# A change to a kernel

A Trainium2 kernel in Tile. Each change is traced through the code before it is run; then its result is given, and at the end why.

## The inputs

From the reference program:

~~~python
kernel_name = 'mk_conv_seq_d4_conv_nhwc128_d1afa3'
~~~

The reference program's inputs, by name, type and shape:

~~~text
x: float32 [4, 64, 64, 128]
L0_conv_qkv_w: float32 [128, 384]
L0_conv_qkv_b: float32 [384]
L0_conv_proj_w: float32 [128, 128]
L0_conv_proj_b: float32 [128]
L0_conv_rpb: float32 [4, 13, 13]
L0_conv_g1_w: float32 [128, 64]
L0_conv_g1_b: float32 [64]
L0_conv_g2_w: float32 [64, 1]
L0_conv_g2_b: float32 [1]
L1_conv_gn_scale: float32 [128]
L1_conv_gn_bias: float32 [128]
L1_conv_wq: float32 [128, 128]
L1_conv_bq: float32 [128]
L1_conv_wk: float32 [128, 128]
L1_conv_bk: float32 [128]
L1_conv_wv: float32 [128, 128]
L1_conv_bv: float32 [128]
L1_conv_wo: float32 [128, 128]
L1_conv_bo: float32 [128]
L2_conv_W_left: float32 [128, 128]
L2_conv_b_left: float32 [128]
L2_conv_W_right: float32 [128, 128]
L2_conv_b_right: float32 [128]
L2_conv_W_gate: float32 [128, 128]
L2_conv_b_gate: float32 [128]
L2_conv_W_eq: float32 [128, 128]
L2_conv_b_eq: float32 [128]
L2_conv_W_out: float32 [128, 128]
L2_conv_b_out: float32 [128]
L2_conv_ln_scale: float32 [128]
L2_conv_ln_bias: float32 [128]
L3_conv_Win: float32 [128, 512]
L3_conv_conv_w: float32 [256, 1, 3, 3]
L3_conv_conv_b: float32 [256]
L3_conv_Wxproj: float32 [256, 10]
L3_conv_dt_weight: float32 [4, 256, 8]
L3_conv_A_log: float32 [1024, 1]
L3_conv_D_param: float32 [1024]
L3_conv_dt_bias: float32 [1024]
L3_conv_gamma: float32 [256]
L3_conv_beta: float32 [256]
L3_conv_Wout: float32 [256, 128]
~~~

## The kernel

This version passes the check below. Parts that the changes do not touch are left out, as marked.

~~~python
from contextlib import ExitStack
import concourse.bass as bass
import concourse.tile as tile
from concourse import mybir
from concourse.masks import make_identity
from concourse._compat import with_exitstack
F32 = mybir.dt.float32
AF = mybir.ActivationFunctionType
ALU = mybir.AluOpType
AX = mybir.AxisListType
PSUM = bass.MemoryType.PSUM
DRAM = bass.MemoryType.DRAM
P = 128
B, H, W, C = 4, 64, 64, 128
L = H * W
NT = L // P
BR, BC = 8, 16
CH = 512
NCH = L // CH
HEADS, HD, KS = 4, 32, 7
NEG = -1.0e30
GH = 64
DI = 256
RANK = 8
NDBL = RANK + 2
MA = {}
MB = {}
COL = {}
ROW = {}
def _layout(into, parts):
    at = 0
    for name, n in parts:
        into[name] = (at, at + n)
        at += n
    return at
NMA = _layout(MA, [("qkv", 384), ("proj", 128), ("g1", GH), ("wq", 128), ("wk", 128), ("right", 128), ("gate", 128),
                   ("out", 128), ("group", 128), ("wv", 128), ("wo", 128), ("left", 128), ("eq", 128), ("cmask", 64)])
NMB = _layout(MB, [("win", 512), ("wout", 256), ("wx", 2 * NDBL)])
NCOL = _layout(COL, [("bq0", 1), ("bk0", 1), ("g1b", 1), ("g2w", 1), ("gn_s", 1), ("gn_b", 1), ("bq", 1), ("bk", 1),
                     ("b_left", 1), ("b_right", 1), ("b_gate", 1), ("b_eq", 1), ("ln_s", 1), ("ln_b", 1),
                     ("conv_b", 2), ("a_log", 8), ("d", 8), ("dt_b", 8), ("gamma", 2), ("beta", 2)])
NROW = _layout(ROW, [("bv0", 128), ("proj_b", 128), ("b_out", 128), ("g2b", 1), ("bv", 128), ("bo", 128)])
RC = CH // W
SC = 2 * CH
class Early:
    pass
def region(n, dy, dx):
    return max(0, -dy - RC * n), min(RC, H - dy - RC * n), max(0, -dx), min(W, W - dx)
@with_exitstack
def conv_seq(ctx, tc, x, mata, matb, cols, rows, rpb, dtw, convw, sel, out):
# ... lines 51 to 53 left out
    dram = ctx.enter_context(tc.tile_pool(name="dram", bufs=1, space=DRAM))
    const = ctx.enter_context(tc.tile_pool(name="const", bufs=1))
    x3_d = [dram.tile([P, L], F32, name=f"x3_d{b}") for b in range(B)]
    def stored(name):
        return [[dram.tile([P, L], F32, name=f"{name}{b}_{f}") for f in range(2)] for b in range(B)]
    ub_d, zf_d = stored("ub_d"), stored("zf_d")
    dbl_d = [dram.tile([NDBL, L], F32, name=f"dbl_d{b}") for b in range(B)]
    ct_d = [dram.tile([1, L], F32, name=f"ct_d{b}") for b in range(B)]
    gw_d, bw_d = dram.tile([P, 2, C], F32, name="gw_d"), dram.tile([P, C], F32, name="bw_d")
    y_d = [
        [
            [[dram.tile([P, SC], F32, name=f"y{t}_{b}{f}{n}") for n in range(L // SC)] for f in range(2)]
# ... lines 66 to 69 left out
    ident = const.tile([P, P], F32, name="ident")
    make_identity(nc, ident)
    col = const.tile([P, NCOL], F32, name="col")
    nc.sync.dma_start(col, cols)
    def cl(name, i=0, n=1, p=P):
        a = COL[name][0] + i
        return col[0:p, a:a + n]
    dt = const.tile([P, DI], F32, name="dt")
    nc.sync.dma_start(dt, dtw)
    na = const.tile([P, 2 * B], F32, name="na")
    nc.scalar.activation(na, cl("a_log", n=2 * B), AF.Exp)
    nc.vector.tensor_scalar(na, na, -1.0, None, ALU.mult)
    big = ctx.enter_context(tc.tile_pool(name="big", bufs=1))
    def ring(shape, name):
        return big.tile(shape, F32, name=name, tag="ring", bufs=5)
# ... lines 85 to 90 left out
):
    nc = tc.nc
    wp = ctx.enter_context(tc.tile_pool(name="wa", bufs=1))
    tmp = ctx.enter_context(tc.tile_pool(name="tmp", bufs=2))
    sml = ctx.enter_context(tc.tile_pool(name="sml", bufs=3))
    psp = ctx.enter_context(tc.tile_pool(name="psA", bufs=1, space=PSUM))
    def ps_s(shape, name):
        return psp.tile(shape, F32, name=name, tag="s", bufs=4)
    def ps_t(shape, name):
        return psp.tile(shape, F32, name=name, tag="t", bufs=2)
    def ps_o(shape, name):
        return psp.tile(shape, F32, name=name, tag="o", bufs=2)
    nma, nrow = MA["wv"][0], ROW["bv"][0]
    ma = wp.tile([P, nma], F32, name="ma")
    nc.sync.dma_start(ma, mata[:, 0:nma])
    row = wp.tile([P, nrow], F32, name="row")
# ... lines 107 to 110 left out
    def m(name, p=P):
        a, e = MA[name]
        return ma[0:p, a:e] if e <= nma else once[0:p, a - nma:e - nma]
    def rw(name, tiles=None):
        a, e = ROW[name]
        r = row[:, a:e] if e <= nrow else once[:, NMA - nma + a - nrow:NMA - nma + e - nrow]
        return r if tiles is None else r.unsqueeze(1).to_broadcast([P, tiles, r.shape[-1]])
    def load_x(b, xt=None, tiles=(0, NT)):
        if xt is None:
            xt = ring([P, NT, C], f"x_{b}")
        src = xf[b].rearrange("(r w) c -> r w c", w=W)
        for j in range(*tiles):
            r, c = BR * (j // 4), BC * (j % 4)
            nc.sync.dma_start(xt[:, j, :], src[r:r + BR, c:c + BC, :])
        return xt
    x_next = load_x(0, tiles=(0, 8))
    cols_of = (19, 22, 19)
    t_d = [dram.tile([BC, HEADS, 2 * KS - 1, n], F32, name=f"t_d{k}") for k, n in enumerate(cols_of)]
    queues = [nc.sync, nc.gpsimd]
    def dma(dst, src):
        queues.reverse()
        return queues[0].dma_start(dst, src)
    neg = tmp.tile([4 * BC, (2 * KS - 1) * 22], F32, name="neg", tag="c512", bufs=9)
# ... lines 134 to 148 left out
    win = wp.tile([P, 2 * DI], F32, name="win")
    nc.sync.dma_start(win, matb[:, MB["win"][0]:MB["win"][1]])
    wx = wp.tile([P, 2, HD], F32, name="wx")
    nc.gpsimd.memset(wx, 0.0)
    cc = wp.tile([P, 2, 9], F32, name="cc0")
# ... lines 154 to 157 left out
    kept_row = wp.tile([P, 2, W], F32, name="kept_row")
    w_le = wp.tile([P, P], F32, name="w_le")
    nc.vector.tensor_tensor(w_le, m("left"), m("eq"), ALU.add)
    b_le = wp.tile([P, 1], F32, name="b_le")
    nc.vector.tensor_tensor(b_le, cl("b_left"), cl("b_eq"), ALU.add)
    b_rs = wp.tile([P, 1], F32, name="b_rs")
    nc.vector.tensor_scalar(b_rs, cl("b_right"), float(W), None, ALU.mult)
    ng2b = wp.tile([P, 1], F32, name="ng2b")
    nc.vector.tensor_scalar(ng2b, rw("g2b"), -1.0, None, ALU.mult)
    sbq0 = wp.tile([P, 1], F32, name="sbq0")
    nc.vector.tensor_scalar(sbq0, cl("bq0"), HD ** -0.5, None, ALU.mult)
    ones = wp.tile([P, P], F32, name="ones")
    nc.vector.memset(ones, 1.0)
    wv_t = tmp.tile([P, P], F32, name="wv_t", tag="c512", bufs=9)
    wvo = wp.tile([P, P], F32, name="wvo")
    vrow = wp.tile([P, C], F32, name="vrow")
    bqk = wp.tile([P, 2], F32, name="bqk")
    spread = tmp.tile([P, 2, P], F32, name="spread", tag="c512", bufs=9)
# ... lines 176 to 193 left out
    def transpose_tiles(src, j0, dst, evac):
        pt = ps_t([P, 4, P], "pt")
        for k in range(4):
            nc.tensor.transpose(pt[:, k, :], src[:, j0 + k, :], ident)
        evac(dst, pt.rearrange("p k t -> p (k t)"))
    def reach(at, n, size):
        first = min(max(at - KS // 2, 0), size - KS)
        return first, min(max(at + n - 1 - KS // 2, 0), size - KS) + KS - first
    def edge(at, n, size):
        return 0 if at == 0 else 2 if at + n == size else 1
    def in_blocks(t, n=4):
        return t.rearrange("p (r b c) -> p r b c", b=n, c=BC)
    v_d = [dram.tile([L, C], F32, name=f"v_d{b}") for b in range(B)]
    edge_d = {}
    def fill_bias(dst, rv, cv, at):
        nk, d = cols_of[cv], dst.rearrange("p (h k) -> p h k", h=HEADS)
        src = t_d[cv].rearrange("q h d k -> q h (d k)")
        first = reach(at, BR, H)[0]
        for qr in range(BR):
            start = reach(at + qr, 1, H)[0]
            to, fr = start - first, start - (at + qr) + KS - 1
            dma(d[BC * qr:BC * qr + BC, :, to * nk:(to + KS) * nk], src[:, :, fr * nk:(fr + KS) * nk])
    def edge_bias(rv):
        t = wp.tile([P, HEADS * 11 * 60], F32, name="be", tag="be")
        if rv in edge_d:
            nc.sync.dma_start(t, edge_d[rv])
        else:
# ... lines 221 to 226 left out
            edge_d[rv] = dram.tile([P, HEADS * 11 * 60], F32, name=f"edge_d{rv}")
            nc.sync.dma_start(edge_d[rv], t)
        return t
    def bias_tiles():
        return [wp.tile([P, HEADS * 14 * n], F32, name=f"bias_m{k}", tag=f"bm{k}") for k, n in enumerate(cols_of)]
    bias_m = bias_tiles()
    bias_d = [dram.tile([P, HEADS * 14 * n], F32, name=f"bias_d{k}") for k, n in enumerate(cols_of)]
# ... lines 234 to 241 left out
    def layer_0(b, xt, edge_t):
        qT = big.tile([P, NT, P], F32, name=f"qT0_{b}", tag="qT")
        kT = big.tile([P, H, W], F32, name=f"kT0_{b}", tag="kT")
        vs = big.tile([P, 30, C], F32, name=f"v0_{b}", tag="v")
        hT = ring([P, L], f"hT_{b}")
        st = sml.tile([P, NCH, 6], F32, name="st1", tag="st1", bufs=1)
        gate = sml.tile([P, NT], F32, name="gate", tag="gate", bufs=2)
        q0, k0, v0 = (MA["qkv"][0] + C * k for k in range(3))
        def pin(ins):
            return tc.keep_in_program_order(ins)
        part_of = {}
        def take_in(n, part):
# ... lines 254 to 257 left out
            if part == 0:
# ... lines 259 to 261 left out
                x = part_of[n] = tmp.tile([P, CH], F32, name="xT", tag="xT", bufs=4)
# ... lines 263 to 276 left out
            elif part == 2:
# ... lines 278 to 281 left out
                vt = tmp.tile([P, 4, C], F32, name="vt", tag="c512", bufs=9)
                pin(nc.vector.tensor_tensor(vt, pv, rw("bv0", 4), ALU.add))
                nc.sync.dma_start(v_d[b][CH * n:CH * n + CH, :].rearrange("(k p) c -> p k c", p=P), vt)
            else:
# ... lines 286 to 288 left out
                g1 = tmp.tile([GH, 4, P], F32, name="g1", tag="g1")
# ... lines 290 to 293 left out
        def gate_of(n):
            g1 = part_of.pop(n)
            pg2 = ps_o([P, 4], "pg2")
            for k in range(4):
                pin(nc.tensor.matmul(pg2[:, k:k + 1], lhsT=g1[:, k, :], rhs=cl("g2w", p=GH), start=True, stop=True))
            g = gate[:, 4 * n:4 * n + 4]
            pin(nc.scalar.activation(g, pg2, AF.Exp, bias=ng2b, scale=-1.0))
            pin(nc.vector.tensor_scalar(g, g, 1.0, None, ALU.add))
            pin(nc.vector.reciprocal(g, g))
        def hand_on(n):
            pt = ps_t([P, 4, P], "pt")
            for k in range(4):
                pin(nc.tensor.transpose(pt[:, k, :], xt[:, 4 * n + k, :], ident))
            h = hT[:, bass.ts(n, CH)]
            pin(nc.scalar.copy(h, pt.rearrange("p k t -> p (k t)")))
            pin(nc.vector.bn_stats(st[:, n, :], h))
        def bias_in(i):
            gb = tmp.tile([P, C], F32, name="gb", tag="gb")
            nc.gpsimd.tensor_scalar(gb, rw("proj_b"), gate[:, i:i + 1], 1.0, ALU.mult, ALU.mult)
            nc.gpsimd.tensor_tensor(xt[:, i, :], xt[:, i, :], gb, ALU.add)
        trios, blocks, edges = {}, {}, {0: edge_t}
        def score(i):
# ... lines 316 to 338 left out
            mx = sml.tile([P, HEADS], F32, name="mx0", tag="mx0", bufs=4)
# ... lines 340 to 354 left out
        def soften(i, heads):
            k = blocks[i]
            if heads[0] == 0:
                k.sm = sml.tile([P, HEADS], F32, name="sm0", tag="sm0", bufs=4)
            for h in heads:
                pin(nc.scalar.activation(
                    k.pr[:, h], k.pr[:, h], AF.Exp, bias=k.mx[:, h:h + 1], accum_out=k.sm[:, h:h + 1]
                ))
        def normalise(i):
            k = blocks[i]
            pin(nc.vector.reciprocal(k.sm, k.sm))
            for h in range(HEADS):
                nc.gpsimd.tensor_scalar(k.pr[:, h], k.pr[:, h], k.sm[:, h:h + 1], 1.0, ALU.mult, ALU.mult)
            k.prT = []
        def by_key(i, g, evac):
            k = blocks[i]
            if g < len(k.tiles):
                at, n, _ = k.tiles[g]
                pt = ps_t([P, HEADS, P], "pt0")
                for h in range(HEADS):
                    pin(nc.tensor.transpose(pt[0:n, h, :], k.pr[:, h, at:at + n], ident))
                prT = tmp.tile([P, HEADS, P], F32, name="prT0", tag="c512", bufs=9)
                pin(evac(prT[0:n], pt[0:n]))
                k.prT.append(prT)
        def value(i):
            k = blocks[i]
            po = ps_o([P, P], "po0")
            for g, (at, n, slot) in enumerate(k.tiles):
                for h in range(HEADS):
                    hp = slice(HD * h, HD * h + HD)
                    pin(nc.tensor.matmul(
                        po[hp, :], lhsT=vs[0:n, slot, hp], rhs=k.prT[g][0:n, h, :],
                        start=(g == 0), stop=(g == len(k.tiles) - 1),
                    ))
            k.oT = tmp.tile([P, P], F32, name="oT0", tag="oT")
            pin(nc.scalar.copy(k.oT, po))
        def project(i):
            k = blocks.pop(i)
            pp = ps_o([P, C], "pp0")
            pin(nc.tensor.matmul(pp, lhsT=k.oT, rhs=m("proj"), start=True, stop=True))
            pin(nc.vector.scalar_tensor_tensor(xt[:, i, :], pp, gate[:, i:i + 1], xt[:, i, :], ALU.mult, ALU.add))
# ... lines 396 to 423 left out
    def layer_1(b, xt, hT, st, between):
        mv = sml.tile([P, 2], F32, name="mv1", tag="mv1", bufs=1)
# ... lines 426 to 428 left out
        gm = sml.tile([P, 1], F32, name="gm", tag="gm", bufs=1)
        nc.vector.tensor_copy(gm, pm)
        dv = sml.tile([P, 1], F32, name="dv", tag="dv", bufs=1)
        nc.vector.tensor_tensor(dv, mv[:, 0:1], gm, ALU.subtract)
        vv = sml.tile([P, 1], F32, name="vv", tag="vv", bufs=1)
# ... lines 434 to 436 left out
        sd = sml.tile([P, 1], F32, name="sd", tag="sd", bufs=1)
        nc.vector.tensor_scalar(sd, pvar, 1e-6, None, ALU.add)
        nc.scalar.activation(sd, sd, AF.Sqrt)
        ga = sml.tile([P, 1], F32, name="ga", tag="ga", bufs=1)
        nc.vector.reciprocal(ga, sd)
        nc.vector.tensor_tensor(ga, ga, cl("gn_s"), ALU.mult)
        qT = big.tile([P, L], F32, name=f"qT1_{b}", tag="qT")
        kT = big.tile([P, L], F32, name=f"kT1_{b}", tag="kT")
        v = big.tile([P, NT, C + 1], F32, name=f"v1_{b}", tag="v")
# ... lines 446 to 461 left out
        G = 4
        class Block:
            pass
        def start(i):
            k = Block()
            k.st = ring([P, NT, P], "st")
            k.mx = tmp.tile([P, 2 * G, P], F32, name="mx1", tag="mx1")
            return k
        def score(i, k, g):
            ps = ps_s([P, G, P], "sc1")
            for r in range(G):
                nc.tensor.matmul(
                    ps[:, r, :], lhsT=kT[:, bass.ts(G * g + r, P)], rhs=qT[:, bass.ts(i, P)], start=True, stop=True
                )
            nc.scalar.copy(k.st[:, G * g:G * g + G, :], ps)
            if g == 3:
                nc.vector.tensor_tensor(k.mx, k.st[:, 0:8, :], k.st[:, 8:16, :], ALU.max)
            elif g in (5, 7):
                nc.vector.tensor_tensor(k.mx, k.mx, k.st[:, 4 * g - 4:4 * g + 4, :], ALU.max)
        def fold(k):
            mx = k.mx
            for n in (4, 2, 1):
                nc.vector.tensor_tensor(mx[:, 0:n, :], mx[:, 0:n, :], mx[:, n:2 * n, :], ALU.max)
        def soften(k):
# ... lines 486 to 488 left out
            nm = sml.tile([P, 1], F32, name="nm1", tag="nm1")
            nc.vector.tensor_reduce(nm, pt, AX.X, ALU.max, negate=True)
            dm = tmp.tile([P, P], F32, name="dm1", tag="dm1")
# ... lines 492 to 498 left out
        def value(k, g):
            if g == 0:
                k.po = ps_o([P, C + 1], "po1")
            for j in range(G * g, G * g + G):
                nc.tensor.matmul(k.po, lhsT=k.st[:, j, :], rhs=v[:, j, :], start=(j == 0), stop=(j == NT - 1))
        def finish(i, k):
            ri = sml.tile([P, 1], F32, name="ri1", tag="ri1")
            nc.vector.reciprocal(ri, k.po[:, C:C + 1])
            nc.vector.scalar_tensor_tensor(xt[:, i, :], k.po[:, 0:C], ri, xt[:, i, :], ALU.mult, ALU.add)
        blocks = {}
        for i in range(NT + 2):
# ... lines 510 to 522 left out
            between(i)
    def by_block(t, order):
        return t.rearrange("p (b r c) -> p " + order, b=4, c=BC)
    eps = wp.tile([P, 1], F32, name="eps2")
    nc.vector.memset(eps, 1e-5)
    fresh = {}
    def layer_2(b, xt):
        kept = {}
        def turn(n):
            xT = tmp.tile([P, CH], F32, name="x2T", tag="c512", bufs=9)
            transpose_tiles(xt, 4 * n, xT, nc.scalar.copy)
            rs = sml.tile([P, CH // W], F32, name="rs", tag="rs")
            nc.vector.tensor_reduce(rs, by_block(xT, "r b c"), AX.XY, ALU.add)
            kept[n] = xT, rs
        def mix(n):
# ... lines 538 to 540 left out
            rt = sml.tile([P, CH // W], F32, name="rt", tag="rt")
            nc.vector.tensor_scalar(rt, pr, b_rs, None, ALU.add)
            pg = ps_s([P, CH], "pg2")
            nc.tensor.matmul(pg, lhsT=m("gate"), rhs=xT, start=True, stop=True)
            sg = tmp.tile([P, CH], F32, name="sg", tag="c512", bufs=9)
# ... lines 546 to 548 left out
            o1 = tmp.tile([P, CH], F32, name="o1", tag="c512", bufs=9)
# ... lines 550 to 556 left out
        def add(n):
# ... lines 558 to 563 left out
            mv = sml.tile([P, 4, 2], F32, name="mv2", tag="mv2")
            for k in range(4):
                st = sml.tile([P, 6], F32, name="st2", tag="st2")
                nc.vector.bn_stats(st, xt[:, 4 * n + k, :])
                nc.vector.bn_aggr(mv[:, k, :], st)
            rd = sml.tile([P, 4], F32, name="rd2", tag="rd2")
# ... lines 570 to 572 left out
        def norm(n):
# ... lines 574 to 578 left out
            if stays:
                x3 = fresh[n] = tmp.tile([P, CH], F32, name="x3k", tag="g1")
            else:
                x3 = tmp.tile([P, CH], F32, name="x3", tag="c512", bufs=9)
# ... lines 583 to 591 left out
    def by_image_rows(t):
        return t.rearrange("p (i j) -> p i j", j=W)
    def front(b):
        xh = wp.tile([P, 2, 2, RC + 2, W], F32, name="xh", tag="be")
        accs = [wp.tile([P, 2, CH], F32, name=f"acc{k}", tag=f"bm{2 * k}") for k in range(2)]
        u0 = wp.tile([P, 2, CH], F32, name="u0", tag="bm1")
        x_of, parts_of, sums, u_of = {}, [], {}, {}
        def at_end(i, n):
            return i == B - 1 and n >= 4
        def by_product(i, n):
            return n == 3 or at_end(i, n)
        def load(i, n):
            if at_end(i, n):
                x_of[i, n] = fresh.pop(n)
                return
            x = x_of[i, n] = tmp.tile([P, CH], F32, name="xc", tag="g1")
            nc.sync.dma_start(x, x3_d[i][:, bass.ts(n, CH)])
        def project(i, n):
            me = n & 1
            for f in range(2):
                pi = ps_s([P, CH], "pi")
                nc.tensor.matmul(pi, lhsT=win[:, P * f:P * f + P], rhs=x_of[i, n], start=True, stop=True)
                nc.scalar.copy(xh[:, me, f, 1:RC + 1, :], by_image_rows(pi))
            if n == 4 and i < b:
                nc.gpsimd.tensor_copy(xh[:, me, :, 0, :], kept_row)
            elif n > 0:
                nc.gpsimd.tensor_copy(xh[:, me, :, 0, :], xh[:, 1 - me, :, RC, :])
                nc.gpsimd.tensor_copy(xh[:, 1 - me, :, RC + 1, :], xh[:, me, :, 1, :])
        def project_row(i, n):
            me = n & 1
            x = tmp.tile([P, W], F32, name="xr", tag="oT")
            nc.sync.dma_start(x, x3_d[i][:, CH * n:CH * n + W])
            pi = ps_t([P, 2, W], "pr3")
            for f in range(2):
                nc.tensor.matmul(pi[:, f, :], lhsT=win[:, P * f:P * f + P], rhs=x, start=True, stop=True)
            nc.scalar.copy(xh[:, 1 - me, :, RC + 1, :], pi)
            nc.gpsimd.tensor_copy(kept_row, xh[:, 1 - me, :, RC, :])
        def silu(i, n, to, of):
            ins = nc.scalar.activation(to, of, AF.Silu)
            if not at_end(i, n):
                tc.keep_in_program_order(ins)
        def gate(i, n):
            x = x_of.pop((i, n))
            for f in range(2):
                pz = ps_s([P, CH], "pz")
                nc.tensor.matmul(pz, lhsT=win[:, DI + P * f:DI + P * f + P], rhs=x, start=True, stop=True)
                zf = tmp.tile([P, CH], F32, name="zf", tag="c512", bufs=9)
                silu(i, n, zf, pz)
                nc.sync.dma_start(zf_d[i][f][:, bass.ts(n, CH)], zf)
        def tap(n, f, dy, dx):
            r0, r1, c0, c1 = region(n, dy, dx)
            t = 3 * (dy + 1) + dx + 1
            acc = by_image_rows(accs[n & 1][:, f, :])[:, r0:r1, c0:c1]
            return acc, xh[:, n & 1, f, 1 + r0 + dy:1 + r1 + dy, c0 + dx:c1 + dx], cc[:, f, t:t + 1]
        def begin(n, f):
            acc, x, c = tap(n, f, 0, 0)
            nc.scalar.activation(acc, x, AF.Identity, bias=cl("conv_b", f), scale=c)
        def taps(i, n):
            v = (1, 0) if n < NCH - 1 else (-1, 0)
            gp, ve = [v, (-1, 1), (1, -1), (1, 1)], [(-v[0], 0), (0, -1), (0, 1), (-1, -1)]
            return (gp[:2], ve + gp[2:]) if (i, n) == (B - 1, NCH - 1) else (gp, ve)
        def multiply(i, n, f, which):
            for k in which:
                dy, dx = taps(i, n)[0][k]
                acc, x, c = tap(n, f, dy, dx)
                if k == 0:
                    sums[n, f] = tmp.tile([P, CH], F32, name="gsum", tag="c512", bufs=9)
                    nc.scalar.activation(by_image_rows(sums[n, f]), x, AF.Copy, scale=c)
                else:
                    p = tmp.tile([P, CH], F32, name="tp", tag="xT", bufs=4)
                    p = by_image_rows(p)[:, 0:acc.shape[1], 0:acc.shape[2]]
                    nc.scalar.activation(p, x, AF.Copy, scale=c)
                    parts_of.append((i, n, f, k, p))
        def add_parts():
            for i, n, f, k, p in parts_of:
                of = taps(i, n)[0]
                r0, r1, c0, c1 = region(n, *of[k])
                a = by_image_rows(sums[n, f])[:, r0:r1, c0:c1]
                nc.gpsimd.tensor_tensor(a, a, p, ALU.add)
                if k == len(of) - 1:
                    acc = accs[n & 1][:, f, :]
                    nc.gpsimd.tensor_tensor(acc, acc, sums.pop((n, f)), ALU.add)
            parts_of.clear()
        def add_taps(i, n, f):
            for dy, dx in taps(i, n)[1]:
                acc, x, c = tap(n, f, dy, dx)
                nc.vector.scalar_tensor_tensor(acc, x, c, acc, ALU.mult, ALU.add)
        def diagonals():
            dg = x_of["dg"] = ring([P, 2, 9, P], "dg")
            for f in range(2):
                for t in range(9):
                    nc.gpsimd.tensor_scalar(dg[:, f, t, :], ident, cc[:, f, t:t + 1], None, ALU.mult)
        def convolve_by_pe(i, n, f):
            ps = ps_o([P, CH], "pc3")
            sums.setdefault(n, []).append(ps)
            order = [(0, 0)] + [(dy, dx) for dy in (-1, 0, 1) for dx in (-1, 0, 1) if (dy, dx) != (0, 0)]
            for k, (dy, dx) in enumerate(order):
                r0, r1, c0, c1 = region(n, dy, dx)
                nc.tensor.matmul(
                    by_image_rows(ps)[:, r0:r1, c0:c1], lhsT=x_of["dg"][:, f, 3 * (dy + 1) + dx + 1, :],
                    rhs=xh[:, n & 1, f, 1 + r0 + dy:1 + r1 + dy, c0 + dx:c1 + dx], start=(k == 0), stop=(k == 8),
                )
        def activate(i, n, apart=False):
            if apart:
                u_of[i, n] = [tmp.tile([P, CH], F32, name="u1", tag="c512", bufs=9) for _ in range(2)]
                for f in range(2):
                    if (i, n) in ((B - 1, 5), (B - 1, 6)):
                        nc.scalar.activation(u_of[i, n][f], sums[n][f], AF.Silu, bias=cl("conv_b", f))
                    else:
                        silu(i, n, u_of[i, n][f], accs[n & 1][:, f, :])
            else:
                u_of[i, n] = [u0[:, f, :] for f in range(2)]
                silu(i, n, u0, accs[n & 1])
        def sum_of(i, n, f, b):
            at = L - CH * (n + 1) if i & 1 else CH * n
            return y_d[(i ^ b) >> 1][b][f][at // SC][:, at % SC:at % SC + CH]
        def load_du(i, n):
            for f in range(2):
                z = x_of[i, n, "z", f] = tmp.tile([P, CH], F32, name="du", tag="c512", bufs=9)
                nc.sync.dma_start(z, sum_of(i, n, f, i - 1))
        def lower(i, n):
            lo, hi = CH * n, CH * n + CH
            u = u_of[i, n]
            pd = ps_t([P, P], "pd")
            for f in range(2):
                for g in range(4):
                    nc.tensor.matmul(
                        pd[HD * g:HD * g + HD, :], lhsT=wx[:, f, :], rhs=u[f][:, bass.ts(g, P)],
                        start=(f == 0), stop=(f == 1),
                    )
            dq = tmp.tile([P, P], F32, name="dq", tag="gb")
            nc.scalar.copy(dq, pd)
            for g in range(4):
                nc.sync.dma_start(dbl_d[i][:, lo + P * g:lo + P * g + P], dq[HD * g:HD * g + NDBL, :])
            if by_product(i, n):
                pb = ps_s([P, CH], "pb3")
                for g in range(4):
                    r = HD * g + RANK
                    nc.tensor.matmul(
                        pb[:, bass.ts(g, P)], lhsT=ident[:, r:r + 1].to_broadcast([P, P]), rhs=dq, start=True, stop=True
                    )
            else:
                bb = x_of[i, n, "b"] = tmp.tile([P, CH], F32, name="bb0", tag="c512", bufs=9)
                nc.sync.dma_start(bb, dbl_d[i][RANK:RANK + 1, lo:hi][0].partition_broadcast(P))
            for f in range(2):
                if i & 1:
                    du = x_of.pop((i, n, "z", f))
                    nc.vector.scalar_tensor_tensor(du, u[f][:, ::-1], cl("d", 2 * i + f), du, ALU.mult, ALU.add)
                    for b2 in range(B):
                        nc.sync.dma_start(sum_of(i, n, f, b2), du)
                else:
                    du = tmp.tile([P, CH], F32, name="du", tag="c512", bufs=9)
                    nc.scalar.activation(du, u[f], AF.Copy, scale=cl("d", 2 * i + f))
                    nc.sync.dma_start(sum_of(i, n, f, i), du)
            if by_product(i, n):
                times_b(i, n, pb, nc.vector)
        def times_b(i, n, bb, engine):
            for f, u in enumerate(u_of.pop((i, n))):
                engine.tensor_tensor(u, u, bb, ALU.mult)
                nc.sync.dma_start(ub_d[i][f][:, bass.ts(n, CH)], u)
        def turn_c(i, part):
            if part == 0:
                ct = x_of["c"] = tmp.tile([W, 2, W], F32, name="ct", tag="gb")
                nc.sync.dma_start(ct[:, 0, :], by_image_rows(dbl_d[i][RANK + 1:RANK + 2, :])[0])
            else:
                ct = x_of.pop("c")
                pt = ps_t([W, W], "pt3")
                nc.tensor.transpose(pt, ct[:, 0, :], ident[0:W, 0:W])
                nc.scalar.copy(ct[:, 1, :], pt)
                nc.sync.dma_start(by_image_rows(ct_d[i])[0], ct[:, 1, :])
        def output_weights():
            a = MB["wout"][0]
            wo, gw, bb, bw = (tmp.tile([P, 2, C], F32, name=k, tag="c512", bufs=9) for k in ("wo3", "gw0", "bb3", "bw0"))
# ... lines 765 to 779 left out
        whole = [(b - 1, 4 + j) for j in range(4)] if b > 0 else [None] * 4
# ... lines 781 to 783 left out
        u_at = [4 * k + 7 for k in range(6)] + [30, 32 + (b == B - 1)]
        def convolve(i, n, fs, half):
            for f in fs:
                if half == 0:
                    begin(n, f)
                multiply(i, n, f, range(len(taps(i, n)[0]))[2 * half:2 * half + 2])
            for f in fs if half else []:
                add_taps(i, n, f)
        def end(i):
            c = B - 1
            for n, at in ((5, 30), (6, 34), (7, 38)):
                if i == at:
                    load(c, n)
                    project(c, n)
                if i == at + (4 if n == 6 else 1):
                    gate(c, n)
            if i in (30, 31):
                convolve(c, 4, range(2), i - 30)
            if i in (35, 36):
                convolve_by_pe(c, 5, i - 35)
            if i == 38:
                convolve_by_pe(c, 6, 0)
                convolve_by_pe(c, 6, 1)
            if i == 38:
                convolve(c, 7, range(2), 0)
                convolve(c, 7, range(2), 1)
            for n, at in ((4, 35), (5, 37), (6, 39), (7, 39)):
                if i == at - 1:
                    load_du(c, n)
                if i == at:
                    activate(c, n, True)
                if i == at + 1:
                    lower(c, n)
            if i == NT:
                early.ub = big.tile([P, L], F32, name="ub_0", tag="qT")
                early.dbl, early.cb = ring([P, L], "dbl"), ring([P, L], "cb_0")
                for k in range(2):
                    nc.sync.dma_start(early.dbl[32 * k:32 * k + NDBL, :], dbl_d[k])
                for g in range(2):
                    nc.sync.dma_start(early.ub[:, bass.ts(g, L // 2)], ub_d[0][0][:, bass.ts(g, L // 2)])
                nc.sync.dma_start(early.cb, dbl_d[0][RANK + 1:RANK + 2, :][0].partition_broadcast(P))
        def turn(i):
# ... lines 826 to 832 left out
            if j < 8:
# ... lines 834 to 838 left out
                if now and j < 7:
                    convolve(*now, (r // 2,), r & 1)
                elif now and r < 2:
                    convolve(*now, range(2), r)
                if r == 3:
                    for c in takes[j]:
                        gate(*c)
                    for c in takes[j + 1] if j < 7 else []:
                        load(*c)
            for c, at in zip(whole, u_at):
                if c and i == at - 1 and c[0] & 1:
                    load_du(*c)
                if c and i == at:
                    activate(*c, at >= 32)
                if c and i == at + 1:
                    lower(*c)
                if c and i == at + 2 and not by_product(*c):
                    times_b(*c, x_of.pop((*c, "b")), nc.gpsimd)
            if b > 0 and i in (22, 24):
                turn_c(b - 1, (i - 22) // 2)
            if b == 0 and i == 3:
# ... lines 860 to 871 left out
        for _ in coming:
            pass
        parts = layer_2(b, xt)
# ... lines 875 to 898 left out
def layer_3(ctx, tc, of, dt, na, ident, cl, big, early, x3_d, ub_d, zf_d, y_d, dbl_d, ct_d, gw_d, bw_d):
    nc = tc.nc
    def pool(name, bufs=1, **kw):
        return tc.tile_pool(name=name, bufs=bufs, reuse_waits="tile", **kw)
    wp = ctx.enter_context(pool("wb"))
    gw = wp.tile([P, 2, C], F32, name="gw")
    bw = wp.tile([P, C], F32, name="bw")
    eps = wp.tile([P, 1], F32, name="eps")
    ct = wp.tile([W, 2, W], F32, name="ct")
    def place(name, tag, bufs=1):
        return big.tile([P, L], F32, name=name, tag=tag, bufs=bufs)
    dbl, ub_s, cb_s = early.dbl, [early.ub, wp.tile([P, L], F32, name="ub_1")], [early.cb, place("cb_1", "v")]
# ... lines 911 to 913 left out
    def by_rows(t):
        return t.rearrange("p (i j) -> p i j", j=W)
    def turn_c(b, pt):
        nc.tensor.transpose(pt, ct[:, 0, :], ident[0:W, 0:W])
        nc.scalar.copy(ct[:, 1, :], pt)
        nc.sync.dma_start(by_rows(bc_d[b][2])[0], ct[:, 1, :])
    def load_ub(f, k):
        for g in range(2):
            half = bass.ts(g, L // 2)
            nc.sync.dma_start(ub_s[f][:, half], ub_d[k][f][:, half])
    def load_c(k, t):
        nc.sync.dma_start(cb_s[t], bc_d[k][1 + t][0].partition_broadcast(P))
    def turned(t):
        return t.rearrange("p (i j) -> p j i", j=W)
    def at(t, order, lo, hi):
        t = t[:, ::-1] if order & 1 else t
        t = turned(t) if order & 2 else t.rearrange("p (i j) -> p i j", j=W)
        return t[:, lo // W:hi // W, :]
    for b in range(2, B):
        nc.sync.dma_start(dbl[32 * b:32 * b + NDBL, :], dbl_d[b])
    NSC = L // SC
    with pool("s", 2) as sp, pool("psC", 2, space=PSUM) as psp:
        todo = []
        for k in range(B):
            one, two = k & 1, 1 - (k & 1)
            for part, f in enumerate((one, two, two, one)):
# ... lines 940 to 946 left out
                for at_n in range(NSC):
                    n = NSC - 1 - at_n if k & 1 else at_n
                    todo.append((loads, [(f, k, 2 * (part >> 1) + q, n) for q in range(2)]))
                    loads = []
        def act(ins):
            return tc.keep_in_program_order(ins)
        def deltas(pair):
            pdt = [psp.tile([P, 2, CH], F32, name=f"pdt{j}", tag=f"dt{j}", bufs=1) for j in range(2)]
            for g in range(2):
                for j, (f, k, b, n) in enumerate(pair):
                    o, g0 = 32 * b, SC * n + CH * g
                    nc.tensor.matmul(
                        pdt[j][:, g, :], lhsT=dt[o:o + RANK, P * f:P * f + P],
                        rhs=at(dbl[o:o + RANK, :], k & 2, g0, g0 + CH), start=True, stop=True,
                    )
            parts = []
            for j, (f, k, b, n) in enumerate(pair):
                de = sp.tile([P, SC], F32, name="de", tag="de", bufs=4)
                act(nc.scalar.activation(
                    de, pdt[j].rearrange("p g t -> p (g t)"), AF.Softplus, bias=cl("dt_b", 2 * k + f)
                ))
                inp = sp.tile([P, SC], F32, name="inp", tag="inp", bufs=4)
                nc.gpsimd.tensor_tensor(
                    by_rows(inp), by_rows(de), at(ub_s[f], b ^ (k & 1), SC * n, SC * n + SC), ALU.mult
                )
                parts.append((de, inp))
            return parts
        def decay(step, de):
            f, k = step[0:2]
            h = psp.tile([P, SC], F32, name="h", tag="h")
            act(nc.scalar.activation(h, de, AF.Exp, scale=na[:, 2 * k + f:2 * k + f + 1]))
            return h
        ends, late = {}, []
        def back(f, k, b, n, inp, h):
            order = b ^ (k & 1)
            lo, hi = SC * n, SC * (n + 1)
            first, last = (NSC - 1, 0) if k & 1 else (0, NSC - 1)
            way = slice(None, None, -1) if k & 1 else slice(None)
            prev = 0.0 if n == first else ends[b]
            nc.vector.tensor_tensor_scan(h[:, way], h[:, way], inp[:, way], prev, ALU.mult, ALU.add)
            if n != last:
                ends[b] = sp.tile([P, 1], F32, name="end", tag="end", bufs=4)
# ... lines 989 to 993 left out
            there, here = y_d[k >> 1][b][f][m], ys[b][:, SC * m:SC * m + SC]
            if f == 1 and k == 2:
                nc.vector.tensor_tensor(here[:, flip], h, c, ALU.mult)
                late.append((here, there))
            else:
                yo = sp.tile([P, SC], F32, name="yo", tag="yo", bufs=6)
                nc.vector.tensor_tensor(yo[:, flip], h, c, ALU.mult)
                nc.gpsimd.dma_start(here if f == 1 and k == 3 else there, yo, accum_op=ALU.add)
        parts = deltas(todo[0][1])
        for j, ((loads, pair), after) in enumerate(zip(todo, todo[1:] + [None])):
            for load, *args in loads:
                load(*args)
            coming = deltas(after[1]) if after else None
            hs = [decay(step, de) for step, (de, _) in zip(pair, parts)]
            if late and todo[j][1][0][0:2] != (1, 2):
                nc.gpsimd.dma_start(*late.pop(0), accum_op=ALU.add)
            for step, (_, inp), h in zip(pair, parts, hs):
                back(*step, inp, h)
            if j == 0:
                nc.sync.dma_start(gw, gw_d)
                nc.sync.dma_start(bw, bw_d)
                nc.sync.dma_start(ct[:, 0, :], by_rows(bc_d[B - 1][1])[0])
            if j == 18:
                turn_c(B - 1, psp.tile([P, 2, CH], F32, name="pt3", tag="dt0", bufs=1)[0:W, 0, 0:W])
            parts = coming
        assert not late
    with pool("o", 2) as op, pool("psD", 2, space=PSUM) as psp:
        def pin(ins):
            return tc.keep_in_program_order(ins)
        yts = [cb_s[0], ub_s[0], cb_s[1], ub_s[1]]
        gm = op.tile([P, 2, C + 1], F32, name="gm3", tag="gm3", bufs=1)
# ... lines 1025 to 1030 left out
        def load_turned(b):
            for m in range(NSC):
                pin(nc.sync.dma_start(yts[b][:, bass.ts(m, SC)], y_d[1][b][0][m]))
        def load(j):
            b, n = chunks[j]
            c = held[j] = Chunk()
            c.yl = op.tile([P, 2, CH], F32, name="yl", tag="yl", bufs=4)
            c.zc = op.tile([P, 2, CH], F32, name="zc", tag="zc", bufs=4)
            lo = L - CH * (n + 1) if b & 1 else CH * n
            for f in range(2):
                pin(nc.sync.dma_start(c.yl[:, f, :], y_d[0][b][f][lo // SC][:, lo % SC:lo % SC + CH]))
                pin(nc.sync.dma_start(c.zc[:, f, :], zf_d[b][f][:, bass.ts(n, CH)]))
        def add_turned(j):
            b, n = chunks[j]
            c = held[j]
            c.yc = op.tile([P, 2, CH], F32, name="yc", tag="yc", bufs=3)
            c.sum = None
            for f, yt in enumerate((yts[b], ys[b])):
                yn = c.yl[:, f, ::-1] if b & 1 else c.yl[:, f, :]
                yr = at(yt, 2 | b & 1, CH * n, CH * n + CH)
                if f == 0 and j % 4 == 2:
                    back_t = op.tile([P, CH], F32, name="back", tag="back", bufs=1)
# ... lines 1053 to 1056 left out
        def times_gate(j):
            c = held[j]
            if c.sum is None:
                pin(nc.vector.tensor_tensor(c.yc, c.yc, c.zc, ALU.mult))
            else:
                ps = psp.tile([P, CH], F32, name="ysum", tag="s", bufs=1)
                for i, part in enumerate(c.sum):
                    pin(nc.tensor.matmul(ps, lhsT=ident, rhs=part, start=(i == 0), stop=(i == 1)))
                pin(nc.vector.tensor_tensor(c.yc[:, 0, :], ps, c.zc[:, 0, :], ALU.mult))
                pin(nc.vector.tensor_tensor(c.yc[:, 1, :], c.yc[:, 1, :], c.zc[:, 1, :], ALU.mult))
        def project(j, p):
            c = held[j]
            if p == 0:
                c.po = []
                c.var = op.tile([P, 4, 2], F32, name="var3", tag="var3", bufs=3)
            py = psp.tile([P, 2, DI], F32, name="py", tag="y", bufs=3)
            po = psp.tile([P, 2, C + 1], F32, name="po3", tag="o", bufs=4)
            for q in range(2):
                ts = bass.ts(2 * p + q, P)
                for f in range(2):
                    pin(nc.tensor.transpose(py[:, q, P * f:P * f + P], c.yc[:, f, ts], ident))
            for q in range(2):
                ts = bass.ts(2 * p + q, P)
                for f in range(2):
                    pin(nc.tensor.matmul(po[:, q, :], lhsT=c.yc[:, f, ts], rhs=gm[:, f, :], start=(f == 0), stop=(f == 1)))
            st = op.tile([P, 6], F32, name="st3", tag="st3", bufs=3)
            pin(nc.vector.bn_stats(st, py[:, 0, :]))
            pin(nc.vector.bn_aggr(c.var[:, 2 * p, :], st))
            nm = op.tile([P, 1], F32, name="nm3", tag="nm3", bufs=3)
            pin(nc.scalar.activation(nm, po[:, 1, C:C + 1], AF.Copy, scale=-1.0 / 16))
            sq = op.tile([P, DI], F32, name="sq3", tag="sq3", bufs=2)
            pin(nc.scalar.activation(
                sq, py[:, 1, :], AF.Square, bias=nm, scale=1.0 / 16, accum_out=c.var[:, 2 * p + 1, 1:2]
            ))
            c.po.append(po)
        def root(j):
            c = held[j]
            c.rd = op.tile([P, 4], F32, name="rd3", tag="rd3", bufs=3)
            pin(nc.scalar.activation(c.rd, c.var[:, :, 1], AF.Sqrt, bias=eps))
        def give_out(j, p):
            b, n = chunks[j]
            c = held[j]
            if p == 0:
                pin(nc.vector.reciprocal(c.rd, c.rd))
                c.ot = op.tile([P, 4, C], F32, name="ot", tag="ot", bufs=3)
# ... lines 1102 to 1131 left out
def packed(v):
    import numpy as np
    def put(n, parts, where):
        a = np.zeros((P, n), np.float32)
        for name, value in parts.items():
            value = value.reshape(value.shape[0], -1)
            a[0:value.shape[0], where[name][0]:where[name][1]] = value
        return a
    def halves(a):
        return a.reshape(-1, P).T
# ... lines 1142 to 1182 left out
def kernel(**inputs):
# ... lines 1184 to 1188 left out
    args = {
        k: nc.dram_tensor(f"in_{k}", a.shape, mybir.dt.from_np(a.dtype), kind="ExternalInput").ap()
        for k, a in arrays.items()
    }
    out = nc.dram_tensor("out", (B, H, W, C), F32, kind="ExternalOutput").ap()
# ... lines 1194 to 1198 left out
~~~

## The check

Each version is built for the chip and then run in the instruction-level simulator with its race detector on. The run must end, and the outputs must be finite and agree with the reference within bounds. A version can fail by a data race, a semaphore race, a deadlock, NaN or inf, wrong values, a read of memory that it has not written, or a refusal by the build. The simulator fills memory that was never written with NaN and refuses most reads of bytes that still belong to an earlier tile. Tile gives a tile its slot at its first write; tiles of one tag take their slots in the order in which the code first writes them, while other ready work may be reordered; a deadlock over slots is found when the kernel is built.

## Change 1, to the kernel above

~~~diff
--- before.py
+++ after.py
@@ -612,11 +612,12 @@
                 pi = ps_s([P, CH], "pi")
                 nc.tensor.matmul(pi, lhsT=win[:, P * f:P * f + P], rhs=x_of[i, n], start=True, stop=True)
                 nc.scalar.copy(xh[:, me, f, 1:RC + 1, :], by_image_rows(pi))
+            row = nc.vector if at_end(i, n) and n > 5 else nc.gpsimd
             if n == 4 and i < b:
                 nc.gpsimd.tensor_copy(xh[:, me, :, 0, :], kept_row)
             elif n > 0:
-                nc.gpsimd.tensor_copy(xh[:, me, :, 0, :], xh[:, 1 - me, :, RC, :])
-                nc.gpsimd.tensor_copy(xh[:, 1 - me, :, RC + 1, :], xh[:, me, :, 1, :])
+                row.tensor_copy(xh[:, me, :, 0, :], xh[:, 1 - me, :, RC, :])
+                row.tensor_copy(xh[:, 1 - me, :, RC + 1, :], xh[:, me, :, 1, :])
         def project_row(i, n):
             me = n & 1
             x = tmp.tile([P, W], F32, name="xr", tag="oT")
@@ -649,7 +650,7 @@
         def taps(i, n):
             v = (1, 0) if n < NCH - 1 else (-1, 0)
             gp, ve = [v, (-1, 1), (1, -1), (1, 1)], [(-v[0], 0), (0, -1), (0, 1), (-1, -1)]
-            return (gp[:2], ve + gp[2:]) if (i, n) == (B - 1, NCH - 1) else (gp, ve)
+            return (gp[:2], ve + gp[2:]) if i == B - 1 and n in (5, 7) else (gp, ve)
         def multiply(i, n, f, which):
             for k in which:
                 dy, dx = taps(i, n)[0][k]
@@ -681,22 +682,29 @@
             for f in range(2):
                 for t in range(9):
                     nc.gpsimd.tensor_scalar(dg[:, f, t, :], ident, cc[:, f, t:t + 1], None, ALU.mult)
-        def convolve_by_pe(i, n, f):
-            ps = ps_o([P, CH], "pc3")
-            sums.setdefault(n, []).append(ps)
-            order = [(0, 0)] + [(dy, dx) for dy in (-1, 0, 1) for dx in (-1, 0, 1) if (dy, dx) != (0, 0)]
+        def convolve_by_pe(i, n, f, part=None):
+            if part != 1:
+                sums[n, f] = ps_o([P, CH], "pc3")
+            ps = sums[n, f]
+            order = [(dy, dx) for dy in (-1, 0, 1) for dx in (-1, 0, 1) if (dy, dx) != (0, 0)]
+            order = order[5:] if part == 1 else [(0, 0)] + order
             for k, (dy, dx) in enumerate(order):
                 r0, r1, c0, c1 = region(n, dy, dx)
-                nc.tensor.matmul(
+                if dy == 1 and part is not None:
+                    r0, r1 = (RC - 1, RC) if part else (0, RC - 1)
+                ins = nc.tensor.matmul(
                     by_image_rows(ps)[:, r0:r1, c0:c1], lhsT=x_of["dg"][:, f, 3 * (dy + 1) + dx + 1, :],
-                    rhs=xh[:, n & 1, f, 1 + r0 + dy:1 + r1 + dy, c0 + dx:c1 + dx], start=(k == 0), stop=(k == 8),
+                    rhs=xh[:, n & 1, f, 1 + r0 + dy:1 + r1 + dy, c0 + dx:c1 + dx], start=(k == 0 and part != 1),
+                    stop=(k == len(order) - 1 and part != 0),
                 )
+                if k == 0:
+                    tc.keep_in_program_order(ins)
         def activate(i, n, apart=False):
             if apart:
                 u_of[i, n] = [tmp.tile([P, CH], F32, name="u1", tag="c512", bufs=9) for _ in range(2)]
                 for f in range(2):
-                    if (i, n) in ((B - 1, 5), (B - 1, 6)):
-                        nc.scalar.activation(u_of[i, n][f], sums[n][f], AF.Silu, bias=cl("conv_b", f))
+                    if i == B - 1 and (n, f) in ((6, 0), (6, 1), (7, 0)):
+                        nc.scalar.activation(u_of[i, n][f], sums.pop((n, f)), AF.Silu, bias=cl("conv_b", f))
                     else:
                         silu(i, n, u_of[i, n][f], accs[n & 1][:, f, :])
             else:
@@ -705,10 +713,12 @@
         def sum_of(i, n, f, b):
             at = L - CH * (n + 1) if i & 1 else CH * n
             return y_d[(i ^ b) >> 1][b][f][at // SC][:, at % SC:at % SC + CH]
-        def load_du(i, n):
+        def copy_du(i, n):
+            m = (L - CH * (n + 2)) // SC
             for f in range(2):
-                z = x_of[i, n, "z", f] = tmp.tile([P, CH], F32, name="du", tag="c512", bufs=9)
-                nc.sync.dma_start(z, sum_of(i, n, f, i - 1))
+                for b2 in range(B):
+                    if b2 != i - 1:
+                        nc.sync.dma_start(y_d[(i ^ b2) >> 1][b2][f][m], y_d[(i ^ (i - 1)) >> 1][i - 1][f][m])
         def lower(i, n):
             lo, hi = CH * n, CH * n + CH
             u = u_of[i, n]
@@ -734,14 +744,11 @@
                 bb = x_of[i, n, "b"] = tmp.tile([P, CH], F32, name="bb0", tag="c512", bufs=9)
                 nc.sync.dma_start(bb, dbl_d[i][RANK:RANK + 1, lo:hi][0].partition_broadcast(P))
             for f in range(2):
+                du = tmp.tile([P, CH], F32, name="du", tag="c512", bufs=9)
+                nc.scalar.activation(du[:, ::-1] if i & 1 else du, u[f], AF.Copy, scale=cl("d", 2 * i + f))
                 if i & 1:
-                    du = x_of.pop((i, n, "z", f))
-                    nc.vector.scalar_tensor_tensor(du, u[f][:, ::-1], cl("d", 2 * i + f), du, ALU.mult, ALU.add)
-                    for b2 in range(B):
-                        nc.sync.dma_start(sum_of(i, n, f, b2), du)
+                    nc.gpsimd.dma_start(sum_of(i, n, f, i - 1), du, accum_op=ALU.add)
                 else:
-                    du = tmp.tile([P, CH], F32, name="du", tag="c512", bufs=9)
-                    nc.scalar.activation(du, u[f], AF.Copy, scale=cl("d", 2 * i + f))
                     nc.sync.dma_start(sum_of(i, n, f, i), du)
             if by_product(i, n):
                 times_b(i, n, pb, nc.vector)
@@ -791,29 +798,41 @@
                 add_taps(i, n, f)
         def end(i):
             c = B - 1
-            for n, at in ((5, 30), (6, 34), (7, 38)):
-                if i == at:
-                    load(c, n)
-                    project(c, n)
-                if i == at + (4 if n == 6 else 1):
-                    gate(c, n)
+            if i in (30, 34, 38):
+                n = i // 4 - 2
+                load(c, n)
+                project(c, n)
+            if i == 31:
+                gate(c, 5)
             if i in (30, 31):
                 convolve(c, 4, range(2), i - 30)
+            if i == 34:
+                convolve(c, 5, range(2), 0)
+                convolve(c, 5, range(2), 1)
+                activate(c, 4, True)
             if i in (35, 36):
-                convolve_by_pe(c, 5, i - 35)
+                convolve_by_pe(c, 6, i - 35, 0)
+            if i == 36:
+                lower(c, 4)
+                activate(c, 5, True)
+            if i == 37:
+                lower(c, 5)
+                gate(c, 6)
             if i == 38:
-                convolve_by_pe(c, 6, 0)
-                convolve_by_pe(c, 6, 1)
-            if i == 38:
-                convolve(c, 7, range(2), 0)
-                convolve(c, 7, range(2), 1)
-            for n, at in ((4, 35), (5, 37), (6, 39), (7, 39)):
-                if i == at - 1:
-                    load_du(c, n)
-                if i == at:
-                    activate(c, n, True)
-                if i == at + 1:
-                    lower(c, n)
+                convolve(c, 7, (1,), 0)
+                convolve(c, 7, (1,), 1)
+                for f in range(2):
+                    convolve_by_pe(c, 6, f, 1)
+                activate(c, 6, True)
+                convolve_by_pe(c, 7, 0)
+                lower(c, 6)
+                gate(c, 7)
+            if i == 39:
+                activate(c, 7, True)
+            if i == 40:
+                lower(c, 7)
+                for n in (2, 4, 6):
+                    copy_du(c, n)
             if i == NT:
                 early.ub = big.tile([P, L], F32, name="ub_0", tag="qT")
                 early.dbl, early.cb = ring([P, L], "dbl"), ring([P, L], "cb_0")
@@ -845,9 +864,10 @@
                         gate(*c)
                     for c in takes[j + 1] if j < 7 else []:
                         load(*c)
+            for k, at in ((0, 16), (2, 28), (4, 32)):
+                if i == at and whole[k] and whole[k][0] & 1:
+                    copy_du(*whole[k])
             for c, at in zip(whole, u_at):
-                if c and i == at - 1 and c[0] & 1:
-                    load_du(*c)
                 if c and i == at:
                     activate(*c, at >= 32)
                 if c and i == at + 1:
@@ -971,9 +991,11 @@
                 )
                 parts.append((de, inp))
             return parts
-        def decay(step, de):
+        def states():
+            return psp.tile([P, SC], F32, name="h", tag="h")
+        def decay(step, de, h=None):
             f, k = step[0:2]
-            h = psp.tile([P, SC], F32, name="h", tag="h")
+            h = h or states()
             act(nc.scalar.activation(h, de, AF.Exp, scale=na[:, 2 * k + f:2 * k + f + 1]))
             return h
         ends, late = {}, []
@@ -999,12 +1021,15 @@
                 yo = sp.tile([P, SC], F32, name="yo", tag="yo", bufs=6)
                 nc.vector.tensor_tensor(yo[:, flip], h, c, ALU.mult)
                 nc.gpsimd.dma_start(here if f == 1 and k == 3 else there, yo, accum_op=ALU.add)
+        hs = [states() for _ in range(2)]
         parts = deltas(todo[0][1])
+        hs = [decay(step, de, h) for step, (de, _), h in zip(todo[0][1], parts, hs)]
         for j, ((loads, pair), after) in enumerate(zip(todo, todo[1:] + [None])):
             for load, *args in loads:
                 load(*args)
             coming = deltas(after[1]) if after else None
-            hs = [decay(step, de) for step, (de, _) in zip(pair, parts)]
+            if j > 0:
+                hs = [decay(step, de) for step, (de, _) in zip(pair, parts)]
             if late and todo[j][1][0][0:2] != (1, 2):
                 nc.gpsimd.dma_start(*late.pop(0), accum_op=ALU.add)
             for step, (_, inp), h in zip(pair, parts, hs):
~~~

### Trace

1. Hunks.
- `project`: the halo copies in `xh` move to VectorE for image 3, n = 6, 7.
- `taps`: chunk (3,5) also gets the two/six split.
- `convolve_by_pe`: gains `part`; the PSUM tile (tag "o", bufs 2) is stored as `sums[n, f]`; the dy = 1 taps are split by rows; the first matmul is pinned.
- `activate`: PSUM source for (6,0), (6,1), (7,0).
- `load_du` becomes `copy_du`, a DRAM to DRAM copy within `y_d`.
- `lower`: `du` comes from ScalarE, written reversed for odd i; an accumulating GpSimd DMA adds it into `y_d[0][i-1]`.
- `end`: new schedule.
- `turn`: `copy_du` at i = 16, 28, 32.
- `layer_3`: the first two "h" tiles are made before `deltas`.

2. `row`: `xh` is SBUF fp32, one input, start partition 0, legal on VectorE. Rows copied are unchanged. In `end`, project(3,6) at i = 34 has me = 0. It overwrites chunk 4, whose taps were traced at 30 and 31, and fills row RC+1 of chunk 5 just before convolve(3,5). project(3,7) at 38 overwrites chunk 5, read at 34.

3. `n = i // 4 - 2`: 30 gives 5, 34 gives 6, 38 gives 7, the old pairs.

4. `taps(3,5)`: v = (1,0); gp[:2] = (1,0), (-1,1); the VectorE list holds the other six. Half 0 runs k = 0, 1, and half 1 slices `range(2)[2:4]`, empty. region(5,1,0) = rows 0..8, columns 0..64, so `gsum` is written whole at k = 0. For (3,7), v = (-1,0) and region gives rows 0..8, also whole.

5. When do the GpSimd parts reach `acc`? `add_parts` folds them in, and its call is not printed (`turn` is partly left out). Old code: convolve(c,7) at 38, activate at 39; regular path: half 1 at i, activate a step later or more. New code: convolve(3,4) half 1 at 31, activate at 34; convolve(3,5) at 34, activate at 36; convolve(3,7) at 38, activate at 39. Every gap is at least the one step the old (3,7) had. Keys: `sums[7,1]` is gsum, `sums[7,0]` is PSUM, and `sums[6,f]` is PSUM only. `accs[0]` (chunk 4) and `accs[1]` (chunk 5, read at 36, rewritten for f = 1 at 38) do not clash.

6. Split accumulation for chunk 6. `order` without centre: (-1,-1), (-1,0), (-1,1), (0,-1), (0,1), (1,-1), (1,0), (1,1); `order[5:]` is the three dy = 1 taps. Part 0: the centre has start=True over all 512 columns; dy = 1 covers rows 0..6 and reads `xh` rows 2..8, all written by project(3,6). Part 1 covers row 7 and reads `xh` row 9, written by project(3,7) earlier in step i = 38. Each tile of 512 fp32 fills one bank. The Trainium skill, page "PSUM — Partial Sum Buffer", says a first matmul clears the bits of its bank, and no other group enters these banks, so part 1 adds.

7. Is tag "o" held too long? Both slots are taken at 35 and 36 and freed by activate(3,6) at 38. A deadlock needs another "o" tile first written between, ahead of something activate(3,6) needs. Other printed users at this stage: `project`, `gate` and `mix` use "s", `lower` uses "t" and "s", `transpose_tiles` uses "t". `po1` ends by loop index NT+1 = 33. `mix`, `add` and `norm` of `layer_2` are partly left out; if chunk 7 of those takes "o" at 36 or 37, then project(3,7), which needs `fresh[7]`, could not run. The printed lines do not show this. The (7,0) tile is made after activate(3,6) and waits only on it. The pins follow trace order: part 0, part 0, part 1, part 1, (7,0).

8. Tag "g1" (bufs 2) holds `x3k`: gate(3,6) now runs at 37, earlier than the old 38; gate(3,7) at 38. Release comes sooner. Tag "c512" (bufs 9) loses the long-held `load_du` tiles; at 38 live are two `u1`, one gsum, `bb` absent for `by_product`, two `du`, `zf`, within nine.

9. Sums in `y_d`. Odd i, old: read `y[0][i-1]` (holding d·u of image i-1), add reversed d·u, write to `sum_of(i,n,f,b2)` for all b2. New: for i = 1, sum_of(1,n,f,0) = `y[0][0]` at L-CH(n+1). It accumulates onto what even image 0 wrote with a plain DMA. For i = 3, `y[0][2]`. The base is the same one the old load read, and `load_du` came one step before activation, so it was written earlier still. `du[:, ::-1]` from `u[f]` equals `u[f][:, ::-1]` in order. Accumulate on GpSimd is the SWDGE form that the Trainium skill, page "DMA: Bandwidth & Descriptors", requires; Tile orders it after the write of that tile.

10. Negative step on a ScalarE output: unit step -1 in the free dimension, SBUF, partition dimension untouched. The Trainium skill does not say that ScalarE refuses it; it stays a build risk.

11. `copy_du` coverage. m = (4096-512(n+2))//1024: n = 0 gives 3, 2 gives 2, 4 gives 1, 6 gives 0. Chunks n and n+1 land at m: n = 0 at 3584, n = 1 at 3072, both m = 3. Destinations for i = 3: `y[1][0]`, `y[1][1]`, `y[0][3]`; source `y[0][2]`. Same set as before.

12. Which chunks are covered? `whole` starts as (b-1, 4..7) and is indexed to k = 7 by `u_at`, so the left-out line appends (b, 0..3) by that count. whole[0] = (b-1,4), lowered at 8, its partner at 12, copy at 16. whole[2] = (b-1,6), lowered at 16 and 20, copy at 28. whole[4] = (b,0), lowered at 24 and 28, copy at 32. Is (b,2) copied? For b = 3, `end` copies n = 2, 4, 6 at 40, after lower(3,2) at 31, lower(3,3) at 34, lower(3,7) at 40. For image 1: at b = 1, k = 4 copies (1,0), m = 3; at b = 2, k = 0 copies (1,4), k = 2 copies (1,6). Chunk pair (1,2),(1,3), m = 2, then has no copy under this reading.

13. Test of that reading. lower(1,3) runs at u_at 32+1 = 33 in b = 1. Copy calls exist only at k = 0, 2, 4 and in `end`. Image 1 needs four copies; it appears in `whole` at b = 1 and b = 2. With four leading entries (b-1,4..7), b = 2 gives two copies through k = 0, 2. The other two must come from k = 4 alone at b = 1, which is one call; k = 0, 2 at b = 1 hold image 0, even. At most three copies result, unless k = 4 at b = 2 is image 1. `project` has `n == 4 and i < b`, and `project_row` keeps the row, consistent with chunks 0..3 done at step b. The comprehension for `whole` is printed; `end` copying n = 2 for image 3 confirms that k = 4 covers only n = 0. So `y[0][1][f][2]`, `y[1][2][f][2]`, `y[1][3][f][2]` are never written.

14. `back` accumulates into `there = y_d[k >> 1][b][f][m]` with `accum_op=ALU.add`, and `load`/`load_turned` read these tiles. The accumulate reads never-written DRAM, filled with NaN, which, if no check stops the run first, reaches the output for images 1 to 3.

15. `states`: two "h" tiles for bufs 2, first written in `decay` in order; j = 0 skips the second call. Sound.

16. Ranking. The missing copy for image 1, m = 2, is certain on every schedule if the build passes. The "o" deadlock and the reversed ScalarE write are only possible. Forecast: a read of DRAM never written, else seen as NaN.

Verdict before the run: it reads memory that it has not written, or goes out of bounds (chance of passing: 12 in 100).

### Result

The version produced NaN or inf.

~~~text
NonfiniteError: y1_312_152 has 131072 nan elements, 100%
~~~

## Trying a fix

Steps 12 and 13 found it: `y1_312` is t = 1, b = 3, f = 1, n = 2, and 131072 = 128 x 1024 is that whole tile. Image 1 needs its pair 2, 3 copied once both are lowered; early in the b = 2 turns is safe.

~~~diff
--- before.py
+++ after.py
@@ -868,4 +868,6 @@
                 if i == at and whole[k] and whole[k][0] & 1:
                     copy_du(*whole[k])
+            if i == 12 and whole[0] and whole[0][0] & 1:
+                copy_du(b - 1, 2)
             for c, at in zip(whole, u_at):
                 if c and i == at:
~~~

Only b = 2 has an odd image in `whole[0]`, so the patch adds one call, `copy_du(1, 2)`, with m = 2. Image 1 then has m = 3, 2, 1, 0, and image 3 already had four. `lower(1, 3)` precedes it by a whole image and no new tile is made. The remaining risk is a wrong value or a race that the NaN hid, such as the unprinted call of `add_parts`; that weighs little. Chance of passing: 86 in 100.

The patched version passed the check.

The run confirms that the missing copy was the fault. The patch cures it: it fills the six tiles and gives up no part of the change; it was run in the simulator, not on a chip. "By a whole image" is false: `lower(1, 3)` runs at i = 33 of b = 1, the copy at i = 12 of b = 2. That the later entries of `whole` are (b, 0..3) rests on a left-out line, as in step 12. No other printed place needs mending.

## Why change 1 failed

The rule comes from the code: each tile of `y_d` must be written before `layer_3` adds into it or reads it. Before the change the loop over `b2` in `lower` wrote all four destinations for every chunk of an odd image, so no schedule could miss one. A chip would be harmed too (not run): the d·u term would be replaced by stale DRAM contents.

The trace in hindsight. Steps 12 and 13 decided it. Step 12 inferred the tail of `whole` from left-out lines; the message and the patched version's pass bear it out.

Step 14 is false for the reported tile: "`load`/`load_turned` read these tiles". They read `y_d[0][b][f]` and `y_d[1][b][0]`; `y_d[1][b][1]` is neither read by them nor accumulated into. It is the source of the `late` DMA, `dma_start(*late.pop(0), accum_op=ALU.add)`, which is likely the reader; the message names no instruction. "Reaches the output" was not run.

Steps 5, 7 and 8 rested on left-out lines; the count in step 8 names none of the "c512" tiles of `layer_2`, whose schedule is not printed. The build accepted the tag "o" schedule and the reversed ScalarE write, and the patched version keeps both, in the simulator only. No second fault showed. Step 16 and the verdict put the wrong kind of failure first: the read of the unwritten tile was not refused as unwritten, it met the NaN fill, and the run ended with `NonfiniteError`, which step 16 gave second.

To carry over. When a write to all destinations per chunk is replaced by copies scheduled at fixed steps, list every (image, block) pair that the old write filled and tick each against a call in the new schedule, including the pairs finished at the end of one pass.
